# A change to a kernel

A Trainium2 kernel in Tile. Each change is traced through the code before it is run; then its result is given, and at the end why.

## The inputs

From the reference program:

~~~python
kernel_name = 'mk_adj_preln_d2_adj_128_641b36'
def setup_inputs(seed: int = 0):
    np.random.seed(seed)
    _w = jnp.asarray
    def _rec_inputs():
        import jax
        import jax.numpy as jnp
        _gk = jax.random.key(seed)
        x = -0.003407 + 1.001 * jax.random.normal(jax.random.fold_in(_gk, 1), (3327, 128), jnp.float32)
        _a = jax.random.bernoulli(jax.random.fold_in(_gk, 2), 0.00961827, (3327, 3327))
        _a = jnp.logical_or(_a, jnp.swapaxes(_a, -1, -2))
        _a = jnp.logical_or(_a, jnp.eye(3327, dtype=bool))
        _af = _a.astype(jnp.float32)
        _af = _af * jax.random.uniform(jax.random.fold_in(_gk, 3), (3327, 3327), jnp.float32, 0.05, 1)
        adj = _af
        return x, adj
    x, adj = _rec_inputs()
    def _L0_gnn_setup():
        import jax, jax.numpy as jnp
        import numpy as np
        N = 1024
        IN_DIM = 128
        OUT_DIM = 128
        HEADS = 4
        def _gatv2_head(x, A_shape, w1, w2, a, Wlin):
            x1 = x @ w1
            x2 = x @ w2
            E = jax.nn.leaky_relu(x1[:, None, :] + x2[None, :, :], negative_slope=0.01)
            s = E @ a
            s = jnp.tanh(s / 8.0) * 8.0
            s = jnp.exp(s) * A_shape
            s = s / jnp.sum(s, axis=-1, keepdims=True)
            out = s @ x @ Wlin.T
            return jax.nn.leaky_relu(out, negative_slope=0.01)
        key = jax.random.key(seed)
        ks = jax.random.split(key, 7)
        x = jax.random.normal(ks[0], (N, IN_DIM), dtype=jnp.float32)
        A_shape = jax.random.uniform(ks[1], (N, N), dtype=jnp.float32)
        w1 = jax.random.normal(ks[2], (HEADS, IN_DIM, OUT_DIM), dtype=jnp.float32)
        w2 = jax.random.normal(ks[3], (HEADS, IN_DIM, OUT_DIM), dtype=jnp.float32)
        a = jax.random.normal(ks[4], (HEADS, OUT_DIM), dtype=jnp.float32)
        Wlin = jax.random.normal(ks[5], (HEADS, OUT_DIM, IN_DIM), dtype=jnp.float32) * (1.0 / np.sqrt(IN_DIM))
        w = jax.random.normal(ks[6], (OUT_DIM * HEADS, OUT_DIM), dtype=jnp.float32)
        return {'x': x, 'A_shape': A_shape, 'w1': w1, 'w2': w2, 'a': a, 'Wlin': Wlin, 'w': w}
    _L0_gnn_all = _L0_gnn_setup()
    _L0_gnn_in = {k: v for k, v in _L0_gnn_all.items() if k in ('w1', 'w2', 'a', 'Wlin', 'w', )}
    del _L0_gnn_all
    def _L1_gnn_setup():
        import jax, jax.numpy as jnp
        import numpy as np
        N = 8192
        IN_DIM = 128
        OUT_DIM = 128
        EDGE_P = 0.002
        key = jax.random.key(seed)
        k1, k2, k3, k4 = jax.random.split(key, 4)
        H = jax.random.normal(k1, (N, IN_DIM), dtype=jnp.float32)
        A = (jax.random.uniform(k2, (N, N)) < EDGE_P).astype(jnp.float32)
        limit = np.sqrt(6.0 / (IN_DIM + OUT_DIM)).astype(np.float32)
        W = jax.random.uniform(k3, (OUT_DIM, IN_DIM), minval=-limit, maxval=limit, dtype=jnp.float32)
        bound = 1.0 / np.sqrt(IN_DIM)
        b = jax.random.uniform(k4, (OUT_DIM,), minval=-bound, maxval=bound, dtype=jnp.float32)
        return {'H': H, 'A': A, 'W': W, 'b': b}
    _L1_gnn_all = _L1_gnn_setup()
    _L1_gnn_in = {k: v for k, v in _L1_gnn_all.items() if k in ('W', 'b', )}
    del _L1_gnn_all
    return {
        "x": x,
        "adj": adj,
        "L0_gnn_w1": _L0_gnn_in["w1"],
        "L0_gnn_w2": _L0_gnn_in["w2"],
        "L0_gnn_a": _L0_gnn_in["a"],
        "L0_gnn_Wlin": _L0_gnn_in["Wlin"],
        "L0_gnn_w": _L0_gnn_in["w"],
        "L1_gnn_W": _L1_gnn_in["W"],
        "L1_gnn_b": _L1_gnn_in["b"],
    }
~~~

## The kernel

This version passes the check below. Parts that the changes do not touch are left out, as marked.

~~~python
from contextlib import ExitStack
import concourse.bass as bass
import concourse.tile as tile
from concourse import mybir
from concourse.bass import ds
from concourse.masks import make_identity
from concourse._compat import with_exitstack
F32 = mybir.dt.float32
AF = mybir.ActivationFunctionType
OP = mybir.AluOpType
AX = mybir.AxisListType
PSUM = bass.MemoryType.PSUM
P = 128
# ... lines 14 to 16 left out
BANK = 512
def _inv_sqrt(nc, pool, out, v):
# ... lines 19 to 26 left out
    nc.vector.tensor_scalar(q, q, -0.5, 1.5, op0=OP.mult, op1=OP.add)
    nc.vector.tensor_mul(out, r, q)
def _norm_relu(nc, pool, out, x):
    _, nb, d = x.shape
    big = [P, nb, d]
    tot = pool.tile([P, nb], F32, name="ln_tot")
    nc.vector.tensor_reduce(tot, x, AX.X, OP.add)
    mean = pool.tile([P, nb], F32, name="ln_mean")
    nc.vector.tensor_scalar(mean, tot, 1.0 / d, None, op0=OP.mult)
    nc.vector.tensor_sub(out, x, mean[:, :, None].to_broadcast(big))
    sq = pool.tile(big, F32, name="ln_sq")
    nc.scalar.activation(sq, out, AF.Square)
    sqs = pool.tile([P, nb], F32, name="ln_sqs")
    nc.vector.tensor_reduce(sqs, sq, AX.X, OP.add)
    var = pool.tile([P, nb], F32, name="ln_var")
    nc.vector.tensor_scalar(var, sqs, 1.0 / d, EPS, op0=OP.mult, op1=OP.add)
    rstd = pool.tile([P, nb], F32, name="ln_rstd")
    _inv_sqrt(nc, pool, rstd, var)
    nc.vector.scalar_tensor_tensor(out, out, 0.0, rstd[:, :, None].to_broadcast(big), op0=OP.max, op1=OP.mult)
# ... lines 46 to 48 left out
EXTRA = 40
HALF = 64
OVT = 3
FOUND = 2
FEAT = 64
BODY = 648
ROW = FEAT + BODY + FEAT
PROJ = 133
COLS = 645
WIDE = 712
WORK = 133
def _dense_layer0(tc, nc, x, adj, w1, w2, a, wlin, w, x_sb, ident):
    NP, D = x.shape
    H = w1.shape[0]
    NB = NP // P
    BIG = [P, NB, D]
    parts, at = [], 0
    while at < NP:
        width = 2 * BANK if NP - at > 3 * BANK else NP - at
        parts.append((at, width))
        at += width
# ... lines 70 to 73 left out
    with ExitStack() as l0:
        res = l0.enter_context(tc.tile_pool(name="d_res", bufs=1))
        h_sb = res.tile(BIG, F32, name="d_h")
        hT = res.tile([P, NP], F32, name="d_hT")
        x2T = res.tile([P, H, NP], F32, name="d_x2T")
        w1_sb = res.tile([P, H, D], F32, name="d_w1")
        wlinT = res.tile([P, H, D], F32, name="d_wlinT")
        w_sb = res.tile([P, H, D], F32, name="d_w")
        aT = res.tile([P, H], F32, name="d_aT")
        lin = res.tile([P, H, P], F32, name="d_lin")
        sel = res.tile([P, H, 63], F32, name="d_sel")
        nc.scalar.dma_start(w1_sb, w1.rearrange("h k d -> k h d"))
        nc.scalar.dma_start(w_sb, w.rearrange("(h k) d -> k h d", k=P))
        with tc.tile_pool(name="d_pre", bufs=1) as pre, tc.tile_pool(
            name="d_pre_ps", bufs=4, space=PSUM
        ) as pre_ps:
# ... lines 90 to 96 left out
            for h in range(H):
                nc.tensor.transpose(pt[:, h, :], wlin_sb[:, h, :], ident)
            nc.vector.tensor_copy(wlinT, pt)
            pt = pre_ps.tile([P, H, P], F32, name="d_pre_t")
            nc.tensor.transpose(pt[:, 1, :H], a_sb, ident[:H, :H])
            nc.vector.tensor_copy(aT, pt[:, 1, :H])
            nc.vector.tensor_scalar(lin, aT[:, :, None].to_broadcast([P, H, P]), SLOPE, None, op0=OP.mult)
            nc.vector.memset(sel, 0.0)
            nc.vector.tensor_scalar(sel[:, :, 31], aT, 1.0 - SLOPE, None, op0=OP.mult)
            _norm_relu(nc, pre, h_sb, x_sb)
            for b0 in range(0, NB, 4):
                n = min(4, NB - b0)
                pt = pre_ps.tile([P, 4, P], F32, name="d_pre_t")
                for k in range(n):
                    nc.tensor.transpose(pt[:, k, :], h_sb[:, b0 + k, :], ident)
                nc.vector.tensor_copy(hT[:, b0 * P:(b0 + n) * P], pt[:, :n, :].rearrange("p a b -> p (a b)"))
                for h in range(H):
                    px = pre_ps.tile([P, BANK], F32, name="d_pre_x")
                    nc.tensor.matmul(px[:, :n * P], w2_sb[:, h, :], hT[:, b0 * P:(b0 + n) * P], start=True, stop=True)
                    nc.scalar.copy(x2T[:, h, b0 * P:(b0 + n) * P], px[:, :n * P])
# ... lines 117 to 124 left out
        with tc.For_i(0, NB, 1) as ib:
            adjb = blk.tile([P, NP], F32, name="d_adjb")
# ... lines 127 to 138 left out
            nc.vector.tensor_scalar(bias, pp[:, :H], SLOPE / CAP, None, op0=OP.mult)
            outT = blk.tile([P, H, P], F32, name="d_outT")
            for h in range(H):
                s = spool.tile([P, NP], F32, name="d_s")
                for c0, width in parts:
                    chunks = [(o, min(BANK, width - o)) for o in range(0, width, BANK)]
                    ps = ps_sc.tile([P, 3, BANK], F32, name="d_ps")
                    for c, (o, n) in enumerate(chunks):
                        nc.tensor.matmul(ps[:, c, :n], lin[:, h, :], x2T[:, h, c0 + o:c0 + o + n], start=True, stop=False)
                    for m in range(32):
                        rs = []
                        for g in range(4):
                            r = rpool.tile([P, 3 * BANK - 256], F32, name="d_r")
                            rs.append(r)
                            u = x1T[:, h, 32 * g + m:32 * g + m + 1]
                            src = x2T[:, h, c0:c0 + width]
                            if g == 1:
                                nc.scalar.activation(r[:, :width], src, AF.Relu, bias=u, scale=1.0)
                            else:
                                nc.vector.tensor_scalar(r[:, :width], src, u, 0.0, op0=OP.add, op1=OP.max)
                        for c, (o, n) in enumerate(chunks):
                            for g in range(4):
                                nc.tensor.matmul(
                                    ps[32 * g:32 * g + 32, c, :n],
                                    sel[:, h, 31 - m:63 - m],
                                    rs[g][:, o:o + n],
# ... lines 165 to 167 left out
                    for c, (o, n) in enumerate(chunks):
                        nc.scalar.activation(s[:, c0 + o:c0 + o + n], ps[:, c, :n], AF.Tanh,
                                             bias=bias[:, h:h + 1], scale=1.0 / CAP)
                nc.scalar.activation(s, s, AF.Exp, scale=CAP)
                tot = tpool.tile([P, 1], F32, name="d_tot")
                nc.vector.scalar_tensor_tensor(s, s, 1.0, adjb, op0=OP.mult, op1=OP.mult, accum_out=tot)
# ... lines 174 to 176 left out
                for j0 in range(0, NB, 4):
                    n = min(4, NB - j0)
                    pt = ps_tr.tile([P, 4, P], F32, name="d_tr")
                    for k in range(n):
                        nc.tensor.transpose(pt[:, k, :], s[:, (j0 + k) * P:(j0 + k + 1) * P], ident)
# ... lines 182 to 190 left out
                nc.vector.tensor_scalar(o1, po[:, 0, :], inv, None, op0=OP.mult)
                o2 = tpool.tile([P, P], F32, name="d_o2")
                nc.vector.scalar_tensor_tensor(o2, o1, SLOPE, o1, op0=OP.mult, op1=OP.max)
                pq = ps_tr.tile([P, 4, P], F32, name="d_tr")
                nc.tensor.transpose(pq[:, 0, :], o2, ident)
# ... lines 196 to 200 left out
def _sparse_layers(tc, nc, x, adj, w1, w2, a, wlin, w, gw, gb, gb_sb, gwT, x_sb, dinv, flag, ident, out):
    NP, D = x.shape
    H = w1.shape[0]
    NB = NP // P
    BIG = [P, NB, D]
    SEG = NP // 64
    NT = 32
    NG = 9
    WT = 8
    NW = NT // WT
    LATE = 1
    with ExitStack() as l0:
        res = l0.enter_context(tc.tile_pool(name="res", bufs=1))
        dram = l0.enter_context(tc.tile_pool(name="dram", bufs=1, space=bass.MemoryType.DRAM))
        tables = [dram.tile([(NP + 1) * ROW], F32, name=f"table{k}") for k in range(2)]
        hT_d = dram.tile([P, NP], F32, name="hT_d")
        xn_d = dram.tile([NP, D], F32, name="xn_d")
        part1_d = dram.tile([D, NP], F32, name="part1_d")
        part2_d = dram.tile([D, NP], F32, name="part2_d")
        NS = -(-NB // 4)
        TURN = NP * P + HALF
        AT_d = dram.tile([NB * TURN], F32, name="AT_d")
# ... lines 223 to 232 stand in the diff
        hoff = res.tile([P, 2], F32, name="hoff")
        lower = res.tile([P, P], F32, name="lower")
        first = res.tile([P, 16], F32, name="first")
        rowid = res.tile([P, 1], F32, name="rowid")
        pa = l0.enter_context(tc.tile_pool(name="pa", bufs=1))
        pb = l0.enter_context(tc.tile_pool(name="pb", bufs=2))
        pat = l0.enter_context(tc.tile_pool(name="pat", bufs=3))
        ph = l0.enter_context(tc.tile_pool(name="ph", bufs=2))
        pr = l0.enter_context(tc.tile_pool(name="pr", bufs=2))
        pv = l0.enter_context(tc.tile_pool(name="pv", bufs=1))
        pe_ = l0.enter_context(tc.tile_pool(name="pe", bufs=1))
        ps_tr = l0.enter_context(tc.tile_pool(name="ps_tr", bufs=2, space=PSUM))
        ps_z = l0.enter_context(tc.tile_pool(name="ps_z", bufs=2, space=PSUM))
        ps_s = l0.enter_context(tc.tile_pool(name="ps_s", bufs=1, space=PSUM))
        ps_a = l0.enter_context(tc.tile_pool(name="ps_a", bufs=1, space=PSUM))
        ones = pv.tile([P, D], F32, name="xn")
# ... lines 249 to 262 stand in the diff
        nc.gpsimd.affine_select(tmask, tmask, [[8, 16]], OP.is_ge, 0.0, base=7, channel_multiplier=-1)
        nc.gpsimd.affine_select(qmask, ones[:, :8], [[-16, 8]], OP.is_ge, 0.0, base=0, channel_multiplier=1)
# ... lines 265 to 270 stand in the diff
            return ps_tr.tile([P, 4, P], F32, name="tr").rearrange("p a b -> p (a b)")
        def inv_root(y, v):
            n = v.shape[1]
            yi, vi = y.bitcast(mybir.dt.int32), v.bitcast(mybir.dt.int32)
            nc.vector.tensor_scalar(yi, vi, 1, None, op0=OP.arith_shift_right)
            nc.vector.tensor_scalar(yi, yi, -1.0, float(0x5F3759DF), op0=OP.mult, op1=OP.add)
            yield
            q = pb.tile([P, n], F32, name="q")
            for _ in range(3):
                nc.vector.tensor_mul(q, y, y)
                nc.vector.scalar_tensor_tensor(q, q, -0.5, v, op0=OP.mult, op1=OP.mult)
                nc.vector.scalar_tensor_tensor(y, q, 1.5, y, op0=OP.add, op1=OP.mult)
                yield
        def finished(b):
            return max(0, 4 * (b // 4) - 2)
        def load(b):
            blks[b].adjb = pa.tile([P, NP], F32, name="adjb")
            nc.sync.dma_start(blks[b].adjb, adj[b * P:(b + 1) * P, :])
        def prep(b, k):
            adjb = blks[b].adjb
            csum = pb.tile([P, 6], F32, name="csum")
            sums = [4]
            deg = pb.tile([P, 1], F32, name="deg")
            yield
            def tables_step(j0):
                n = min(4, NB - j0)
                pt = ps_tr.tile([P, 4, P], F32, name="tr")
                for q in range(n):
                    nc.tensor.transpose(pt[:, q, :], adjb[:, (j0 + q) * P:(j0 + q + 1) * P], ident)
                at = pat.tile([P, 4, P], F32, name="at") if b else blks[0].at[j0 // 4 % 4]
                nc.scalar.copy(at[:, :n, :], pt[:, :n, :])
                at0 = b * TURN + j0 * P * P
                eng = nc.scalar if b else nc.sync
                eng.dma_start(AT_d[at0:at0 + n * P * P].rearrange("(b p c) -> p b c", p=P, c=P), at[:, :n, :])
                js = range(min(n, finished(b) - j0))
                if len(js):
                    known.append(known_step(j0, js, at))
            def known_step(j0, js, at):
                assert all(blks[j0 + q].closed for q in js)
                pq = bank()
                for q in js:
                    nc.tensor.matmul(pq[:, :P], x_sb[:, j0 + q, :], at[:, q, :], start=(q == 0), stop=(q == js[-1]))
                yield
                if j0 == 0:
                    k.part1 = pb.tile([P, P], F32, name="part1", bufs=1)
                    nc.scalar.copy(k.part1, pq[:, :P])
# ... lines 317 to 321 left out
            def known_on():
                known[:] = [f for f in known if next(f, "end") != "end"]
            SOME = 8 + 4 * 32
            cand = pb.tile([P, 2, SOME + 4 * 32], F32, name="cand", bufs=1)
# ... lines 326 to 332 left out
            part = NP // 4
            for sgm in range(64):
                if sgm % 32 == 0:
                    codes = pa.tile([P, 2, part], mybir.dt.uint16, name="codes")
                    for i in range(2):
                        c0 = (sgm // 16 + i) * part
                        nc.vector.scalar_tensor_tensor(codes[:, i], adjb[:, c0:c0 + part], 0.0, code[:, c0:c0 + part],
                                                       op0=OP.not_equal, op1=OP.mult, accum_out=csum[:, sgm // 16 + i:sgm // 16 + i + 1])
                        lo, hi = max(c0, b * P), min(c0 + part, (b + 1) * P)
                        if lo < hi:
                            diag = pb.tile([P, P], F32, name="lq", bufs=1)[:, :hi - lo]
                            mine = codes[:, i, lo - c0:hi - c0]
                            nc.vector.scalar_tensor_tensor(diag, mine, -1.0, ident[:, lo - b * P:hi - b * P], op0=OP.mult, op1=OP.mult,
                                                           accum_out=csum[:, sums[0]:sums[0] + 1])
                            nc.vector.tensor_tensor(mine, mine, diag, OP.add)
# ... lines 348 to 358 left out
                    tables_step(tab_at)
                    tab_at += 4
            while tab_at < NB or known:
                known_on()
                if tab_at < NB:
                    tables_step(tab_at)
                    tab_at += 4
                yield
            k.turned = True
            if b:
                k.hTb = pb.tile([P, P], F32, name="hTb")
                nc.sync.dma_start(k.hTb, hT_d[:, b * P:(b + 1) * P])
            hTb = k.hTb
# ... lines 372 to 378 stand in the diff
                top = lists[:, 8 * r:8 * r + 8]
                nc.vector.max(top, flat)
                yield
                if 8 * r + 8 < 2 * SLOTS + EXTRA:
                    nc.vector.match_replace(out=flat, in_to_replace=top, in_values=flat, imm_value=0.0)
                yield
            for r in range(SLOTS // 4):
                yield from select(r)
            lq = pb.tile([P, 4, 8, 16], F32, name="lq", bufs=1)
            nc.vector.tensor_tensor(lq, modsel.rearrange("p (q s) -> p q s", q=8)[:, None].to_broadcast([P, 4, 8, 16]),
                                    lists[:, :64].rearrange("p (c s) -> p c s", c=4)[:, :, None, :].to_broadcast([P, 4, 8, 16]), OP.mult)
            yield
            yield
            yield
            pm = bank()
            for c in range(4):
                nc.tensor.matmul(pm[:, 16 * c:16 * c + 16], lq[:, c].rearrange("p q s -> p (q s)"), tmask, start=True, stop=True)
            yield
            idx = pb.tile([P, NW, 16], mybir.dt.int32, name="idx")
# ... lines 398 to 407 stand in the diff
            dv = pb.tile([P, 3], F32, name="dv", bufs=4)
            nc.vector.tensor_scalar(dv[:, 1:2], deg, 1.0, 1e-30, op0=OP.add, op1=OP.max)
            nc.vector.tensor_scalar(dv[:, 2:], deg, 1.0, 0.0, op0=OP.add, op1=OP.is_gt)
            k.dv = dv
            yield
            ext = lists[:, 64:]
            some = pb.tile([P, EXTRA], F32, name="some")
            cnt = pb.tile([P, 1], F32, name="cnt")
# ... lines 416 to 421 stand in the diff
            nc.tensor.matmul(pm[:, :1], lower, cnt, start=True, stop=True)
            yield
            nc.vector.tensor_sub(ext[:, 40:41], hoff[:, :1], pm[:, :1])
            end = pb.tile([P, 1], F32, name="end")
            nc.vector.tensor_sub(end, ext[:, 40:41], cnt)
            yield
            lsum = pb.tile([P, 1], F32, name="lsum")
            nc.vector.tensor_reduce(lsum, lists[:, :64 + EXTRA], AX.X, OP.add)
            miss = pb.tile([P, 1], F32, name="miss")
            nc.vector.tensor_reduce(miss, csum[:, :sums[0]], AX.X, OP.add)
            nc.vector.tensor_tensor(miss, lsum, miss, OP.not_equal)
            nc.vector.tensor_add(flag, flag, miss)
# ... lines 434 to 471 stand in the diff
            yield
            pm = bank()
            nc.tensor.matmul(pm, hTb, w1_sb.rearrange("p h d -> p (h d)"), start=True, stop=True)
            x1b = pb.tile([P, H * D], F32, name="x1b")
            nc.scalar.copy(x1b, pm)
            yield
            pm = bank()
            for h in range(H):
                nc.tensor.matmul(pm[:, h * P:(h + 1) * P], w1_sb[:, h, :], hTb, start=True, stop=True)
            x1n = pb.tile([P, H, P], F32, name="x1n")
            nc.scalar.activation(x1n, pm[:, :H * P].rearrange("p (h i) -> p h i", h=H), AF.Copy, scale=-1.0)
            pmx = pb.tile([P, 16, H], F32, name="pmx")
            nc.vector.tensor_tensor(pmx, tmask[:, :, None].to_broadcast([P, 16, H]),
                                    p_all[:, b, None, :H].to_broadcast([P, 16, H]), OP.mult)
            yield
            yield
            pm = bank()
            nc.tensor.matmul(pm[:, :16 * H], modsel, pmx.rearrange("p t h -> p (t h)"), start=True, stop=True)
            pex = pb.tile([P, 16, H], F32, name="pex")
            nc.scalar.copy(pex, pm[:, :16 * H].rearrange("p (t h) -> p t h", h=H))
            k.x1b, k.x1n, k.pex = x1b, x1n, pex
            yield
        def rows_in():
            state["turn"] += 1
            return pgs[state["turn"] % 4].tile([P, WT, WIDE], F32, name="g")
        def gather(b, hb, w):
            k = blks[b]
            tab = tables[b % 2].rearrange("(r u) -> r u", u=1)
            if w == NW:
                if b + hb == 0:
                    state["over"] = pe_.tile([P, OVT, WIDE], F32, name="ge")
                    nc.vector.memset(state["over"][HALF:, FOUND:], 0.0)
                g, n, at = state["over"], FOUND, k.idxo[:, hb]
                rows = b * P + HALF * hb
                c0, n0 = (0, FEAT + COLS) if hb == 0 else (FEAT, BODY + FEAT)
# ... lines 507 to 520 stand in the diff
            assert blks[b].turned
            tab, of = tables[b % 2], AT_d[b * TURN:(b + 1) * TURN]
            nc.sync.dma_start(tab[FEAT + BODY:FEAT + BODY + NP * ROW].rearrange("(p r c) -> p r c", p=P, c=ROW)[:, :, :2 * FEAT],
# ... lines 524 to 530 stand in the diff
            for hp in range(2):
                z = ps_z.tile([P, 2, BANK], F32, name="z")
# ... lines 533 to 542 stand in the diff
                        slot()
# ... lines 544 to 549 stand in the diff
                                            k.x1n[:, 2 * hp:2 * hp + 2, r0:r0 + 32, None].to_broadcast([P, 2, 32, 16]), OP.max)
# ... lines 551 to 562 stand in the diff
            f0 = k.f0[hb]
            nt, nk, nm = (WT, 4, 2) if w < NW else (OVT, OVT, 1)
            ssb = ph.tile([P, BANK], F32, name="ssb", bufs=1)
            nc.scalar.copy(ssb[:, :nk * P], s[:, :nk * P])
# ... lines 567 to 573 stand in the diff
            for q in range(nk):
                nc.tensor.transpose(pt[:, q, :], ssb[:, q * P:(q + 1) * P], ident)
            yield
            sc = pb.tile([P, WT, H], F32, name="sc")
            nc.vector.tensor_tensor(sc[:, :nt].rearrange("p (m k) h -> p m k h", m=nm),
                                    pt.rearrange("p k (h m) -> p m k h", m=32)[:, :nm, :nk],
                                    g[:, :, f0 + D:f0 + D + H].rearrange("p (m k) h -> p m k h", m=nm), OP.add)
            nc.vector.tensor_add(sc[:, :nt], sc[:, :nt], k.pex[:, 8 * hb:8 * hb + 8] if w < NW else
                                 k.ex[:, OVT * hb:OVT * hb + OVT, 42:42 + H])
            yield
            yield
            th = pb.tile([P, WT, H], F32, name="th")
            nc.scalar.activation(th[:, :nt], sc[:, :nt], AF.Tanh, scale=1.0 / CAP)
            pe = pb.tile([P, WT, H], F32, name="pe")
            nc.scalar.activation(pe[:, :nt], th[:, :nt], AF.Exp, scale=CAP)
            yield
            yield
            if w == 0:
                k.ag = ps_a.tile([P, 2, 256], F32, name="ag")
            ag = k.ag
            if w < NW:
                wt = pv.tile([P, WT, H, 8], F32, name="wt", bufs=2)
                nc.vector.tensor_tensor(wt, pe[:, :, :, None].to_broadcast([P, WT, H, 8]),
                                        wq[:, :, None, :].to_broadcast([P, WT, H, 8]), OP.mult)
# ... lines 598 to 602 left out
                for t in range(WT):
                    u, cg = t // 4, t % 4
                    nc.tensor.matmul(ag[32 * cg:32 * cg + 32, u, :WORK], wt[:, t].rearrange("p h q -> p (h q)"),
                                     g[:, t, f0:f0 + WORK], start=(w == 0 and t < 4), stop=False, skip_group_check=True)
                allow("g")
                return
            am = pb.tile([P, OVT, HALF], F32, name="am", bufs=1)
            wo = pv.tile([P, OVT, 8, H, 8], F32, name="wo")
            for t in range(OVT):
                nc.vector.scalar_tensor_tensor(am[:, t, :], code[:, :HALF], k.ex[:, OVT * hb + t, 41:42], g[:, t, BODY * hb:BODY * hb + HALF],
                                               op0=OP.is_equal, op1=OP.mult)
                nc.vector.tensor_tensor(wo[:, t], pe[:, t, None, :, None].to_broadcast([P, 8, H, 8]),
                                        am[:, t].rearrange("p (g q) -> p g q", q=8)[:, :, None, :].to_broadcast([P, 8, H, 8]), OP.mult)
                yield
            yield
            yield
            yield
# ... lines 620 to 627 stand in the diff
            ag, b = k.ag, k.b
            yield
            rec = pv.tile([P, 2], F32, name="rec")
            nc.vector.reciprocal(rec, ag[:, :, WORK - 1])
            yield
            yield
            agn = pv.tile([P, 2, D], F32, name="agn")
            for u in range(2):
                nc.scalar.activation(agn[:, u, :], ag[:, u, :D], AF.Copy, scale=rec[:, u:u + 1])
            yield
            yield
            yield
            pt = ps_tr.tile([P, 4, P], F32, name="tr")
            for u in range(2):
                nc.tensor.transpose(pt[:, u, :], agn[:, u, :], ident)
            if hb == 0:
                k.agT = pv.tile([P, 16, H, 8], F32, name="agT")
            nc.scalar.copy(k.agT[:, 8 * hb:8 * hb + 8].rearrange("p t h q -> p (t h q)"), pt[:, :2].rearrange("p a b -> p (a b)"))
# ... lines 646 to 654 left out
            nc.scalar.copy(outT, po)
            yield
            nc.vector.scalar_tensor_tensor(outT, outT, SLOPE, outT, op0=OP.mult, op1=OP.max)
# ... lines 658 to 665 left out
            st = pb.tile([P, 1], F32, name="st")
            nc.vector.scalar_tensor_tensor(xn, x_sb[:, b, :], 1.0, py[:, 0, :], op0=OP.mult, op1=OP.add, accum_out=st)
            nc.vector.tensor_scalar(st, st, -1.0 / D, None, op0=OP.mult)
# ... lines 669 to 672 left out
            nc.scalar.activation(cen, xn, AF.Relu, bias=st, scale=1.0)
            nc.scalar.activation(sq, xn, AF.Square, bias=st, scale=1.0, accum_out=k.dv[:, :1])
# ... lines 675 to 677 left out
            nc.tensor.transpose(pt[:, 0, :], cen, ident)
            nc.scalar.copy(sq, pt[:, 0, :])
            nc.vector.tensor_scalar(k.dv[:, :1], k.dv[:, :1], 1.0 / D, EPS, op0=OP.mult, op1=OP.add)
            yield
            rs = pb.tile([P, 2], F32, name="rs")
            yield from inv_root(rs, k.dv[:, :2])
            nc.vector.tensor_mul(dinv[:, b:b + 1], rs[:, 1:], k.dv[:, 2:])
# ... lines 685 to 688 left out
            nc.vector.scalar_tensor_tensor(cen, ph1[:, 0, :], rs[:, :1], gb_sb, op0=OP.mult, op1=OP.add)
            yield
            nc.scalar.activation(x_sb[:, b, :], cen, AF.Copy, scale=dinv[:, b:b + 1])
            k.closed = True
            yield
        blks = []
        for b in range(NB):
            k = Blk()
            k.f0 = FEAT, 0
            k.g, k.b, k.ready, k.turned, k.closed = {}, b, False, False, False
            blks.append(k)
        NCODE = 20
        NLIST = 42
        NPREP = 72
        SLOTP = 6 * 2 * NG
        AHEAD = 0.5
        preps = [prep(b, blks[b]) for b in range(NB)]
# ... lines 706 to 712 stand in the diff
                while done[b] < NPREP and b * NPREP + done[b] < upto:
                    if next(preps[b], "end") == "end":
                        done[b] = NPREP
                    else:
                        done[b] += 1
                        assert done[b] < NPREP
        def fetch():
            while state["fetched"] < len(fetches):
                b, hb, w = fetches[state["fetched"]]
                kind = "ge" if b < NB and w == NW else "g"
                if state[kind] == 0 or (b < NB and not blks[b].ready):
                    return
                state[kind] -= 1
                if b == NB:
# ... lines 727 to 731 left out
                state["fetched"] += 1
        def allow(kind):
            state[kind] += 1
# ... lines 735 to 739 left out
        def arrived(k, hb, w):
            while any(q[0] is k and q[1:3] == (hb, w) for q in queue):
                issue()
        def slot():
            state["slot"] += 1
            t = state["slot"] / SLOTP
            for todo in (tails, ends):
                todo[:] = [f for f in todo if next(f, "end") != "end"]
# ... lines 748 to 750 left out
            if state["early"] is not None and next(state["early"], "end") == "end":
                state["early"] = None
        PIECE = 11
        PAIR = 2
        BEGUN = 12
        strips = {}
        early = {s: range(finished(4 * s), finished(4 * s) + BEGUN) for s in (1, 2, 3) if finished(4 * s) + BEGUN < NB - 3}
        def columns(v, part):
            at = 0
            while at < len(part):
                s, j = part[at]
                n = 1
                while n < 4 and at + n < len(part) and part[at + n] == (s, j + n):
                    n += 1
                for b in range(4 * s, min(4 * s + 4, NB)):
                    a0 = b * TURN + j * P * P
                    c0 = (b - 4 * s) * P
                    yield v[:, at:at + n, c0:c0 + P], AT_d[a0:a0 + n * P * P].rearrange("(j p i) -> p j i", p=P, i=P)
                at += n
        def strip(part):
# ... lines 771 to 775 left out
            for at, key in enumerate(part):
                strips[key] = v[:, at]
        def begin():
            work = [(s, j) for s in early for j in early[s]]
# ... lines 780 to 782 left out
            thirds = pa.tile([P, NP], F32, name="adjb")[:, :3 * PAIR * BANK].rearrange("p (k j i) -> p k j i", k=3, j=PAIR)
# ... lines 784 to 792 left out
            for i, (s, j) in enumerate(work):
                assert blks[j].closed
                if j == early[s][0]:
                    po = bank()
                nc.tensor.matmul(po, x_sb[:, j, :], thirds[:, i // PAIR % 3, i % PAIR], start=(j == early[s][0]), stop=(j == early[s][-1]))
                if i % PAIR == PAIR - 1:
                    bring(i // PAIR + 3)
                if j == early[s][-1]:
                    part2 = pv.tile([P, H, P], F32, name="outT").rearrange("p h i -> p (h i)")
                    nc.scalar.copy(part2, po)
                    nc.sync.dma_start(part2_d[:, 4 * s * P:4 * s * P + BANK], part2)
                for _ in range(4):
                    yield
        def first_column(s):
            return early[s][-1] + 1 if s in early else finished(4 * s)
        def strip_in(s):
            n = min(4, NB - 4 * s)
            r0 = pr.tile([P, 2, BANK], F32, name="r0").rearrange("p k (b d) -> p k b d", b=4)[:, :, :n]
            r1 = pr.tile([P, 2, BANK], F32, name="r1").rearrange("p k (b d) -> p k b d", b=4)[:, :, :n]
            rows = slice(4 * s * P, (4 * s + n) * P)
# ... lines 813 to 815 left out
            if s in early:
                nc.sync.dma_start(r0[:, 1], part2_d[:, rows].rearrange("p (b i) -> p b i", b=n))
            return n, rows, r0, r1
        def strip_out(s, po, n, rows, r0, r1):
            ot, t, xo = r0[:, 1], r1[:, 1], r0[:, 0]
            po = po[:, :n * P].rearrange("p (b i) -> p b i", b=n)
            if s in early:
                nc.vector.tensor_add(ot, po, ot)
            if finished(4 * s):
                nc.vector.tensor_add(ot, ot if s in early else po, r1[:, 0])
            elif s not in early:
                nc.scalar.copy(ot, po)
# ... lines 828 to 830 left out
            for k in range(n):
                nc.tensor.transpose(pt[:, k, :], ot[:, k, :], ident)
            nc.vector.tensor_add(t, pt[:, :n, :], x_sb[:, 4 * s:4 * s + n, :])
            nc.vector.tensor_tensor(t, t, dinv[:, 4 * s:4 * s + n, None].to_broadcast([P, n, D]), OP.mult)
            nc.vector.scalar_tensor_tensor(xo, t, 0.0, xo, op0=OP.max, op1=OP.add)
# ... lines 836 to 841 left out
        def layer1():
            ending, sums, ins = [], {}, {}
            for i, (s, j) in enumerate(work):
# ... lines 845 to 847 left out
                if s not in sums:
                    sums[s] = ps_z.tile([P, 2, BANK], F32, name="z")[:, 0]
# ... lines 850 to 855 left out
                ending[:] = [f for f in ending if next(f, "end") != "end"]
# ... lines 857 to 863 left out
        fetches = [(b, hb, w) for b in range(NB) for hb in range(2) for w in range(NW + 1)] + [(NB, 0, i) for i in range(len(pieces))]
        with tc.tile_pool(name="pre", bufs=1) as pre, ExitStack() as images:
            lent = pe_.tile([P, OVT, WIDE], F32, name="ge").rearrange("p t c -> p (t c)")[:, :16 * P]
            blks[0].at = list(lent.rearrange("p (i k c) -> p i k c", i=4, k=4)[:, i] for i in range(4))
            lent = [pr.tile([P, 2, BANK], F32, name=name) for name in ("r0", "r1", "r0", "r1")]
# ... lines 869 to 881 left out
            nc.scalar.dma_start(a_bc, a[None, :, :].to_broadcast([P, H, D]))
            nc.scalar.dma_start(w1_sb, w1.rearrange("h k d -> k h d"))
            rq3 = pre.tile([P, 8, 16], F32, name="rq3")
            nc.gpsimd.affine_select(rq3, ones[:, :1].to_broadcast([P, 8, 16]), [[-1, 8], [-8, 16]], OP.is_equal, 0.0,
                                    base=0, channel_multiplier=1)
            rq = pre.tile([P, 8], F32, name="rq")
            nc.vector.tensor_reduce(rq, rq3, AX.X, OP.add)
            nc.vector.tensor_copy(modsel.rearrange("p (q s) -> p q s", q=8), rq[:, :, None].to_broadcast([P, 8, 16]))
            mean = pre.tile([P, NB, 2], F32, name="mean")
            wa = pre.tile([P, 3 * H], F32, name="wa")
            zero = pre.tile([32, ROW // 4], F32, name="zero")
            nc.vector.memset(zero, 0.0)
            nc.sync.dma_start(AT_d.rearrange("(b s) -> b s", b=NB)[:, NP * P:], zero[:NB, :HALF])
            nc.sync.dma_start(tables[0][NP * ROW:].rearrange("(k u) -> k u", k=4), zero[:4])
            nc.sync.dma_start(tables[1][NP * ROW:].rearrange("(k u) -> k u", k=4), zero[:4])
            def norm(b0, n):
# ... lines 898 to 902 left out
                nc.vector.tensor_scalar(var, mean[:, b0:b0 + n, 1], EPS, None, op0=OP.add)
                neg = pre.tile([P, n], F32, name=f"neg{b0}")
                nc.vector.tensor_scalar(neg, mean[:, b0:b0 + n, 0], -1.0, None, op0=OP.mult)
# ... lines 906 to 909 left out
                for k in range(n):
                    if b0:
                        nc.gpsimd.tensor_scalar(cen[:, k], x_sb[:, b0 + k], neg[:, k:k + 1], 0.0, op0=OP.add, op1=OP.max)
                    else:
                        nc.scalar.activation(cen[:, k], x_sb[:, b0 + k], AF.Relu, bias=neg[:, k:k + 1], scale=1.0)
                return cen, rstd
            def weights_of_scores():
                nc.vector.tensor_mul(prod, w2_sb, a_bc)
                nc.vector.tensor_reduce(wa[:, :H], prod, AX.X, OP.add)
# ... lines 919 to 932 left out
            def turn(i):
# ... lines 934 to 954 left out
                px = ps_a.tile([P, 2, 256], F32, name="ag")[:, 0, :12 * H].rearrange("p (k c) -> p k c", k=4)
# ... lines 956 to 1025 left out
        pgs = [l0.enter_context(tc.tile_pool(name=f"pg{i}", bufs=1)) for i in range(4)]
        with tc.manual_schedule():
# ... lines 1028 to 1030 left out
            rs = {}
# ... lines 1032 to 1055 left out
def _dense_layer1(tc, nc, adj, gb_sb, gwT, x_sb, dinv, ident, out):
    NP = adj.shape[0]
    NB = NP // P
    D = gwT.shape[1]
    BIG = [P, NB, D]
    with ExitStack() as l1:
        res = l1.enter_context(tc.tile_pool(name="res1", bufs=1))
# ... lines 1063 to 1118 left out
):
    nc = tc.nc
    NP, D = x.shape
    NB = NP // P
    BIG = [P, NB, D]
    const = ctx.enter_context(tc.tile_pool(name="const", bufs=1))
    ident = const.tile([P, P], F32, name="ident")
# ... lines 1126 to 1132 left out
    with tc.tile_pool(name="chk", bufs=1) as chk, tc.tile_pool(name="chk_ps", bufs=1, space=PSUM) as chk_ps:
        one = chk.tile([P, 1], F32, name="one")
        nc.vector.memset(one, 1.0)
        pf = chk_ps.tile([1, 1], F32, name="chk_f")
        nc.tensor.matmul(pf, flag, one, start=True, stop=True)
# ... lines 1138 to 1171 left out
~~~

## The check

Each version is built for the chip and then run in the instruction-level simulator with its race detector on. The run must end, and the outputs must be finite and agree with the reference within bounds. A version can fail by a data race, a semaphore race, a deadlock, NaN or inf, wrong values, a read of memory that it has not written, or a refusal by the build. The simulator fills memory that was never written with NaN and refuses most reads of bytes that still belong to an earlier tile. Tile gives a tile its slot at its first write; tiles of one tag take their slots in the order in which the code first writes them, while other ready work may be reordered; a deadlock over slots is found when the kernel is built.

## Change 1, to the kernel above

~~~diff
--- before.py
+++ after.py
@@ -223,10 +223,11 @@
         w1_sb = res.tile([P, H, D], F32, name="w1_sb")
         wlinT = res.tile([P, H, D], F32, name="wlinT")
         w_sb = res.tile([P, H, D], F32, name="w_sb")
-        sel = res.tile([P, H, 63], F32, name="sel")
+        sel = res.tile([P, H, 33], F32, name="sel")
         p_all = res.tile([P, NB, 2 * H], F32, name="p_all")
         code = res.tile([P, NP], mybir.dt.uint16, name="code")
-        epos = res.tile([P, 2 * OVT], F32, name="epos")
+        epos = res.tile([P, 2 * FOUND], F32, name="epos")
+        rolled = res.tile([P, P], F32, name="rolled")
         tmask = res.tile([P, 16], F32, name="tmask")
         modsel = res.tile([P, P], F32, name="modsel")
         qmask = res.tile([P, 8], F32, name="qmask")
@@ -249,14 +250,14 @@
         nc.vector.memset(ones, 1.0)
         nc.vector.memset(flag, 0.0)
         nc.gpsimd.iota(code, [[-1, NP]], base=NP, channel_multiplier=0, allow_small_or_imprecise_dtypes=True)
-        nc.gpsimd.iota(epos, [[-P, 2 * OVT]], base=2 * NP, channel_multiplier=-1, allow_small_or_imprecise_dtypes=True)
+        nc.gpsimd.iota(epos, [[-P, 2 * FOUND]], base=2 * NP, channel_multiplier=-1, allow_small_or_imprecise_dtypes=True)
         nc.gpsimd.iota(first[:, :8], [[8, 8]], base=0, channel_multiplier=0, allow_small_or_imprecise_dtypes=True)
         nc.gpsimd.iota(first[:, 8:], [[0, 8]], base=FEAT, channel_multiplier=0, allow_small_or_imprecise_dtypes=True)
         nc.vector.tensor_scalar(first, first, float(NP * ROW), None, op0=OP.add)
         nc.gpsimd.iota(rowid, [[0, 1]], base=0, channel_multiplier=1, allow_small_or_imprecise_dtypes=True)
-        nc.vector.tensor_scalar(hoff[:, :1], rowid, float(HALF), float(OVT * P), op0=OP.is_ge, op1=OP.mult)
+        nc.vector.tensor_scalar(hoff[:, :1], rowid, float(HALF), float(FOUND * P), op0=OP.is_ge, op1=OP.mult)
         nc.vector.tensor_scalar(hoff[:, 1:], hoff[:, :1], float(FOUND * P), None, op0=OP.add)
-        nc.vector.tensor_scalar(rowid, hoff[:, :1], -HALF / (OVT * P), rowid, op0=OP.mult, op1=OP.add)
+        nc.vector.tensor_scalar(rowid, hoff[:, :1], -HALF / (FOUND * P), rowid, op0=OP.mult, op1=OP.add)
         for down in (hoff, rowid):
             nc.vector.tensor_scalar(down, down, -1.0, float(NP), op0=OP.mult, op1=OP.add)
         nc.gpsimd.affine_select(tmask, ones[:, :16], [[-8, 16]], OP.is_ge, 0.0, base=0, channel_multiplier=1)
@@ -265,6 +266,8 @@
         nc.gpsimd.affine_select(qmask, qmask, [[16, 8]], OP.is_ge, 0.0, base=15, channel_multiplier=-1)
         nc.gpsimd.affine_select(lower, ones, [[1, P]], OP.is_gt, 0.0, base=0, channel_multiplier=-1)
         nc.gpsimd.affine_select(lower[:, HALF:], lower[:, HALF:], [[0, HALF]], OP.is_ge, 0.0, base=-HALF, channel_multiplier=1)
+        for c in range(2):
+            nc.vector.tensor_copy(rolled[:, c * HALF:(c + 1) * HALF], ident[:, (1 - c) * HALF:(2 - c) * HALF])
         class Blk:
             pass
         def bank():
@@ -372,7 +375,7 @@
             nc.scalar.activation(adjb, adjb, AF.Copy, accum_out=deg)
             if 0 < b < NB - 1:
                 load(b + 1)
-            lists = pb.tile([P, 64 + 46], F32, name="lists")
+            lists = pb.tile([P, 64 + 51], F32, name="lists")
             k.lists = lists
             flat = cand[:, :, :SOME]
             def select(r):
@@ -398,10 +401,6 @@
             nc.vector.scalar_tensor_tensor(idx, pm[:, :64].rearrange("p (c t) -> p c t", c=4), -float(ROW),
                                            first[:, None, :].to_broadcast([P, NW, 16]), op0=OP.mult, op1=OP.add)
             k.idx = idx
-            k.qv = pb.tile([P, 16 * NW, 8], mybir.dt.bfloat16, name="qv")
-            big = [P, 16 * NW, 8]
-            nc.vector.scalar_tensor_tensor(k.qv, pm[:, :64, None].to_broadcast(big), 0.0, qmask[:, None, :].to_broadcast(big),
-                                           op0=OP.is_gt, op1=OP.mult)
             yield
             for r in range(SLOTS // 4, SLOTS // 4 + EXTRA // 8):
                 yield from select(r)
@@ -416,6 +415,8 @@
             nc.vector.tensor_scalar(some, ext[:, :EXTRA], 0.0, None, op0=OP.is_gt, op1=OP.add, accum_out=cnt)
             nc.scalar.copy(ext[:, 41:42], rowid)
             nc.scalar.copy(ext[:, 42:42 + H], p_all[:, b, H:])
+            nc.scalar.copy(ext[:, 46:47], rowid)
+            nc.scalar.copy(ext[:, 47:47 + H], p_all[:, b, :H])
             yield
             yield
             pm = bank()
@@ -434,38 +435,40 @@
             nc.vector.tensor_tensor(miss, end, hoff[:, 1:], OP.is_lt)
             nc.vector.tensor_add(flag, flag, miss)
             yield
-            oi = pb.tile([P, 2 * OVT * P], F32, name="oi")
-            places = [t.rearrange("p (c e) -> p c e", c=2)[:, :, :FOUND * P] for t in (oi, code[:, :2 * OVT * P])]
-            own = oi.rearrange("p (c u e) -> p c u e", c=2, e=HALF)[:, :, 2 * FOUND:]
-            for u in range(2):
-                nc.scalar.activation(own[:, :, u], ident.rearrange("p (c e) -> p c e", c=2), AF.Copy, scale=1.0 - u)
-            nc.vector.tensor_scalar(places[0], places[1], ext[:, 40:41], None, op0=OP.is_le)
-            yield
-            nc.vector.scalar_tensor_tensor(places[0], places[1], end, places[0], op0=OP.is_gt, op1=OP.mult)
+            oi = pb.tile([P, 2 * FOUND * P], F32, name="oi")
+            nc.vector.tensor_scalar(oi, code[:, :2 * FOUND * P], ext[:, 40:41], None, op0=OP.is_le)
+            yield
+            nc.vector.scalar_tensor_tensor(oi, code[:, :2 * FOUND * P], end, oi, op0=OP.is_gt, op1=OP.mult)
             k.oi = oi
             yield
             yield
             yield
             pm = bank()
             ex_ps = pm[:, :2 * OVT * 46].rearrange("p (t c) -> p t c", c=46)
-            for t in range(2 * OVT):
-                nc.tensor.matmul(ex_ps[:, t, :], oi[:, t * P:(t + 1) * P], ext, start=True, stop=True)
+            for c in range(2):
+                for t in range(FOUND):
+                    nc.tensor.matmul(ex_ps[:, OVT * c + t, :], oi[:, (FOUND * c + t) * P:(FOUND * c + t + 1) * P], ext[:, :46],
+                                     start=True, stop=True)
+                nc.tensor.matmul(ex_ps[:, OVT * c + FOUND, :], rolled if c else ident, ext[:, 5:51], start=True, stop=True)
             yield
             ex = pb.tile([P, 2 * OVT, 46], F32, name="ex")
             nc.scalar.copy(ex, ex_ps)
             yield
-            rel = pb.tile([P, 2 * OVT], F32, name="rel")
-            nc.vector.tensor_sub(rel, epos, ex[:, :, 40])
-            big = [P, 2 * OVT, EXTRA]
+            found = ex.rearrange("p (c t) u -> p c t u", c=2)[:, :, :FOUND]
+            rel = pb.tile([P, 2, FOUND], F32, name="rel")
+            nc.vector.tensor_sub(rel, epos.rearrange("p (c t) -> p c t", c=2), found[:, :, :, 40])
+            big = [P, 2 * FOUND, EXTRA]
             hit = pb.tile(big, F32, name="lq", bufs=1)
-            nc.vector.tensor_tensor(hit, rel[:, :, None].to_broadcast(big), code[:, None, :EXTRA].to_broadcast(big), OP.is_equal)
-            yield
-            nc.vector.tensor_mul(hit, hit, ex[:, :, :EXTRA])
-            hits = pb.tile([P, 2 * OVT], F32, name="hits")
+            nc.vector.tensor_tensor(hit, rel.rearrange("p c t -> p (c t)")[:, :, None].to_broadcast(big),
+                                    code[:, None, :EXTRA].to_broadcast(big), OP.is_equal)
+            yield
+            hit_v = hit.rearrange("p (c t) u -> p c t u", c=2)
+            nc.vector.tensor_mul(hit_v, hit_v, found[:, :, :, :EXTRA])
+            hits = pb.tile([P, 2 * FOUND], F32, name="hits")
             nc.vector.tensor_reduce(hits, hit, AX.X, OP.add)
-            idxo = pb.tile([P, 2, OVT], mybir.dt.int32, name="idxo")
+            idxo = pb.tile([P, 2, FOUND], mybir.dt.int32, name="idxo")
             for c in range(2):
-                nc.vector.tensor_scalar(idxo[:, c], hits[:, c * OVT:(c + 1) * OVT], -float(ROW), float(NP * ROW + FEAT * c),
+                nc.vector.tensor_scalar(idxo[:, c], hits[:, c * FOUND:(c + 1) * FOUND], -float(ROW), float(NP * ROW + FEAT * c),
                                         op0=OP.mult, op1=OP.add)
             k.idxo, k.ex = idxo, ex
             k.ready = True
@@ -507,14 +510,12 @@
                 nc.sync.dma_start(g[:HALF, FOUND, :n0], tables[b % 2][:NP * ROW].rearrange("(r c) -> r c", c=ROW)[rows:rows + HALF, c0:c0 + n0])
             else:
                 g, n, at = rows_in(), WT, k.idx[:, w, WT * hb:WT * hb + WT]
-            whole = (b, hb, w) in ((0, 0, 0), (0, 0, 1), (0, 0, 2), (0, 0, 3), (0, 0, NW), (0, 1, 0), (0, 1, 1), (0, 1, 2), (0, 1, 3), (0, 1, NW))
-            bound = {} if whole else dict(bounds_check=NP * ROW - 1, oob_is_err=False)
             def one(t):
                 lo, hi = (0, FEAT + COLS) if hb == 0 else (0, BODY + FEAT)
                 if w < NW:
                     lo, hi = (8 * t, hi) if hb == 0 else (0, BODY + 8 * t + 8)
                 return nc.gpsimd.indirect_dma_start(out=g[:, t, lo:hi], out_offset=None, in_=tab,
-                                                    in_offset=bass.IndirectOffsetOnAxis(ap=at[:, t:t + 1], axis=0), **bound)
+                                                    in_offset=bass.IndirectOffsetOnAxis(ap=at[:, t:t + 1], axis=0))
             queue.extend((k, hb, w, partial(one, t)) for t in range(n))
             k.g[hb, w] = g
         def weights(b):
@@ -524,7 +525,7 @@
                               of[FEAT:].rearrange("(p r c) -> p r c", p=P, c=P))
             nc.sync.dma_start(tab[:FEAT].rearrange("(p c) -> p c", p=16), of[:FEAT].rearrange("(p c) -> p c", p=16))
         def stage_z(k, hb, m, slot):
-            n = 4 * P if m < 8 else OVT * P
+            n = 4 * P if m < 8 else FOUND * P
             arrived(k, hb, m // 2)
             g = k.g[hb, m // 2]
             out = []
@@ -533,10 +534,13 @@
                 r = pr.tile([P, 2, BANK], F32, name=f"r{hp}")
                 for i in range(2):
                     h = 2 * hp + i
+                    c0 = k.f0[hb] + PROJ + h * D
                     for q in range(n // P):
-                        nc.tensor.matmul(z[:, i, q * P:(q + 1) * P], g[:, m % 2 * 4 + q, k.f0[hb] + PROJ + h * D:k.f0[hb] + PROJ + (h + 1) * D], ident,
+                        nc.tensor.matmul(z[:, i, q * P:(q + 1) * P], g[:, m % 2 * 4 + q, c0:c0 + D], ident,
                                          is_transpose=True, start=(q == 0 or m < 8), stop=(m < 8), skip_group_check=True)
                     if m == 8:
+                        nc.tensor.matmul(z[:, i, n:n + HALF], g[:HALF, FOUND, c0:c0 + D], ident[:HALF, :HALF],
+                                         is_transpose=True, start=False, stop=False, skip_group_check=True)
                         nc.tensor.matmul(z[:, i, :n], k.x1b[:, h * D:(h + 1) * D], k.oi[:, hb * n:(hb + 1) * n],
                                          start=False, stop=True, skip_group_check=True)
                     if i == 0:
@@ -544,6 +548,8 @@
                 slot()
                 if m == 8:
                     nc.scalar.activation(r[:, :, :n], z[:, :, :n], AF.Relu)
+                    nc.vector.tensor_tensor(r[:, :, n:n + HALF], z[:, :, n:n + HALF],
+                                            k.x1n[:, 2 * hp:2 * hp + 2, HALF * hb:HALF * hb + HALF], OP.max)
                 else:
                     r0 = HALF * hb + 32 * (m % 2)
                     nc.vector.tensor_tensor(r.rearrange("p h (i s) -> p h i s", s=16), z.rearrange("p h (i s) -> p h i s", s=16),
@@ -551,12 +557,14 @@
                 out.append(r)
             return out
         def stage_r(k, hb, m, rs):
-            n = 4 * P if m < 8 else OVT * P
+            n = 4 * P if m < 8 else FOUND * P + HALF
             at = m % 2
-            if at == 0:
-                k.s = ps_s.tile([P, BANK], F32, name="s")
+            if state["scores"] is None:
+                state["scores"] = ps_s.tile([P, BANK], F32, name="s")
+                nc.vector.memset(state["scores"], 0.0)
+            k.s = state["scores"]
             for h in range(H):
-                nc.tensor.matmul(k.s[32 * h:32 * h + 32, :n], sel[:, h, 31 - at:63 - at], rs[h // 2][:, h % 2, :n],
+                nc.tensor.matmul(k.s[32 * h:32 * h + 2, :n], sel[:, h, 31 - at:33 - at], rs[h // 2][:, h % 2, :n],
                                  start=(at == 0), stop=(at == 1 or m == 8))
         def finish(k, hb, w):
             g, s = k.g.pop((hb, w)), k.s
@@ -567,7 +575,7 @@
             if w < NW:
                 wq = pb.tile([P, WT, 8], F32, name="wq")
                 diag = bass.AP(g.tensor, g.offset + BODY * hb, [list(g.ap[0]), [WIDE + 8, 8], [1, 8]])
-                nc.vector.tensor_tensor(wq, diag, k.qv[:, 16 * w + WT * hb:16 * w + WT * hb + WT], OP.mult)
+                nc.vector.tensor_tensor(wq, diag, qmask[:, None, :].to_broadcast([P, WT, 8]), OP.mult)
             yield
             yield
             pt = ps_tr.tile([P, 4, P], F32, name="tr")
@@ -620,8 +628,9 @@
             yield
             for t in range(OVT):
                 for u in range(2):
-                    nc.tensor.matmul(ag[:, u, :WORK], wo[:, t, 4 * u:4 * u + 4].rearrange("p g h q -> p (g h q)"),
-                                     g[:, t, f0:f0 + WORK], start=False, stop=(t == OVT - 1), skip_group_check=True)
+                    own = slice(0, P) if t < FOUND else slice(32 * u, 32 * u + 32)
+                    nc.tensor.matmul(ag[:, u, :WORK], wo[own, t, 4 * u:4 * u + 4].rearrange("p g h q -> p (g h q)"),
+                                     g[own, t, f0:f0 + WORK], start=False, stop=(t == OVT - 1), skip_group_check=True)
             allow("ge")
             tails.append(close(k, hb))
         def close(k, hb):
@@ -706,7 +715,7 @@
         queue = deque()
         done = [0] * NB
         state = {"slot": 0, "fetched": 0, "g": 4, "ge": 1}
-        state["early"], state["turn"] = None, -1
+        state["early"], state["turn"], state["scores"] = None, -1, None
         ends, tails = [], []
         def advance(upto):
             for b in range(NB):
~~~

### Trace

1. The hunks, in order.
- `res`: `sel` narrows from 63 to 33 columns, `epos` from 6 to 4; new `rolled` [128, 128].
- Constants: `epos` iota, `hoff[:, :1]` and `rowid` use FOUND (2) in place of OVT (3).
- Two VectorE copies fill `rolled` from `ident`.
- `lists` grows from 110 to 115 columns.
- `k.qv` removed.
- Two ScalarE copies into `ext[:, 46:47]` and `ext[:, 47:51]`.
- `oi` shrinks to 512 columns; six matmuls into `ex_ps` regrouped; `rel`, `hit`, `hits`, `idxo` cover FOUND tiles.
- `gather`: `bounds_check` removed.
- `stage_z`: n = 256 at m = 8, one added 64-row transpose into tag `z`, one added VectorE max into `r`.
- `stage_r`: n = 320 at m = 8, one lasting tile of tag `s` with a memset, two-partition outputs.
- `finish`: `wq` uses `qmask`.
- Overflow matmuls into `ag` take partitions `own`.
- `state["scores"]` starts as None.

2. `sel`. H is 4 and NP is 3328 (26 blocks, the padding lines are left out). The reader takes `sel[:, h, 31 - at:33 - at]`: columns 31:33 at at = 0 and 30:32 at at = 1, inside 33. The lines that fill this `sel` are left out. The vector lands in output row at, as it did with `31 - at:63 - at`.

3. Constants. `hoff[:, :1]` is 0 or 256, `hoff[:, 1:]` 256 or 512, then both become NP minus that. `rowid` = p − 64/256·256 = p − 64 for the upper half, exact. `code[c]` = NP − c, so `oi` column c is 1 where end < NP − c <= `ext[:, 40]`: lower rows take places 0 to 255, upper rows 256 to 511. `stage_z` reads `k.oi[:, hb * n:(hb + 1) * n]` with n = 256, the same ranges. `epos[p, t]` = 2NP − 128t − p for t = 0..3 matches place 128t + p, and `FOUND * c + t` orders `oi`, `rel` and `hits` alike.

4. `ext`. It has 51 columns: 0:40 from `select`, 40 from `tensor_sub`, 41:46 and 46:51 from the copies, all before the matmuls. The own tile multiplies `ext[:, 5:51]`, so `ex` column j holds ext column j + 5: column 41 is `rowid` (46), columns 42:46 are `p_all[:, b, :H]`. Does that differ from the old `p_all[:, b, H:]`? At m = 8 the matmul adds `x1b` through `oi` into z before the Relu. The own tile now takes max(z, −x1), which is relu(z + x1) − x1, the form of the m < 8 tiles, and those add `pex`, built from `p_all[:, b, None, :H]`. The switch to `:H` follows the form.

5. `rolled`. Columns 0:64 are `ident[:, 64:128]`, so output row j < 64 takes ext row j + 64: the upper half for c = 1. For c = 0 `ident` gives rows 0..63. Rows 64..127 hold the other half's finite values. `ex_ps` spans 276 columns of one bank and each matmul has start and stop, so nothing accumulates.

6. `stage_z` at m = 8. Per i, its own bank: q = 0 starts and writes columns 0:128, q = 1 writes 128:256, the new transpose writes 256:320, and the `x1b` matmul adds onto 0:256. The Trainium skill, PSUM — Partial Sum Buffer, states that a starting matmul clears the written-bits of the whole bank on the quadrants it writes, that later matmuls overwrite where clear, and that an fp32 transpose sets its bits. So 256:320 is overwritten, not added. Both operands start at partition 0 with 64 rows; `g[:HALF, FOUND, :n0]` is written by the sync DMA, n0 = 709 or 712, and the last c0 + D is 64 + 133 + 512 = 709 (hb = 0) or 645 (hb = 1). Is the 64-row transpose a different row tile writing the same bank? It starts at row 0 and shares array rows 0..63 with its 128-row neighbours. The ScalarE Relu on `z[:, :, :n]` and the VectorE max on `z[:, :, n:n + HALF]` read one bank; both are in one PSUM tile, where Tile serialises two engines on a bank. The max has one PSUM input.

7. The lasting `s`. The memset writes all 128 × 512 before any read. At at = 0 the matmul starts on partitions 32h, 32h + 1, clearing that quadrant and writing row 0 and zeros in row 1; at = 1 adds. Rows 2..31 stay zero. At m = 8 only 320 columns are written, while `finish` copies nk·P = 384: columns 320:384 hold finite scores from m = 6, 7. After the transpose they belong to partitions 64..127 of t = 2, pass through Tanh and Exp, and the `own` slice never reads them. One tile under `bufs=1` asks for one slot; the copy into `ssb` and the next start are ordered as accesses to one tile, and the order of emission is unchanged.

8. Removed `bounds_check` and `qv`. An empty slot has code 0, so `idx` = NP·ROW + 8t (hb = 0) or NP·ROW + 64 (hb = 1). For hb = 0 the read covers 709 − 8t elements and ends at NP·ROW + 709; for hb = 1, t = 7, it ends at 64 + 712 = 776 = ROW, the last element of `(NP + 1) * ROW`. `idxo` gives 709 and 64 + 712 likewise. That row is zeroed by `tables[k][NP * ROW:]` from `zero[:4]`, 4 × 194 = 776. The `diag` weight of an empty slot is then zero: column 9t + j of the zero row region for hb = 0, 648 + 8t + j < 656 + 8t for hb = 1, both freshly gathered. The mask in `qv` is replaced by these zeros. The zeroing is traced in `pre`, before the gathers on the same DRAM tiles.

9. The `own` matmuls. At t = 2, u = 0 uses partitions 0:32 and u = 1 uses 32:64. Values: `am[p, 2]` is one-hot at column p, so groups 0..3 come from p < 32 and groups 4..7 from 32..63; the slices lose nothing. Placement: `ag` is `[P, 2, 256]` fp32, 2048 bytes, one bank, so `ag[:, 0]` and `ag[:, 1]` share it on all four quadrants. The Trainium skill, TensorE: Matmul & The Clock Gate, states that the row tile follows the operands' start partition and that matmuls on distinct row groups run concurrently. These two sit at rows 0 and 32, back to back in the loop, with no yield between. The PSUM page states that different row tiles cannot access one bank at the same time and that software must order them. They write disjoint columns, 0:133 and 256:389, so no data dependency links them, and Tile gives two TensorE writes queue order only. Before the change both used rows 0:128. This is an unordered pair on one bank, first met at b = 0, hb = 0, w = NW.

10. Remaining points. SBUF: `rolled` adds 512 bytes, while `qv` (2 KiB over two slots) and 256 columns of `oi` go. The left-out schedule lines are unchanged by the diff; yields in `prep` keep their count.

11. Weighing. Steps 2 to 8 close on values, bounds and written memory. Step 9 stays open and holds on every schedule: the row-0 and row-32 matmuls write the bank of `ag` with nothing but queue order. The forecast is a PSUM bank conflict reported by the race detector at the first overflow `finish`; a refusal of the pair at build time ranks second.

Verdict before the run: it fails with a data race (chance of passing: 22 in 100).

### Result

The version failed with a data race.

~~~text
PsumBankConflict: PSUM bank conflict (core 0): PE WRITE(ag_1170) and the earlier PE WRITE(ag_1170) both use PSUM bank 7, partitions 0-31, and nothing orders them: the earlier instruction is PE instruction #466 and engine PE is only synchronized with PE instructions through #440. PSUM collision: two Tensor Engine matmuls from different row tiles (stationary operands at SBUF partitions 0 and 32, tiling mode 32x128) write the same PSUM bank quadrant (partitions 0-127 and 0-127) without ordering. The PE array runs different row tiles of one tiling mode concurrently; on trn2 this is NRT error 1004 (PSUM_COLLISION) at 4 or more fp32 columns per matmul and silently wrong sums at 1-2 columns.
Prior Instruction I-1701 :  PE Matmult out=[dt.float32@ag_1170_set:[[512, 128], [1, 133]]] in=[dt.float32@ge_806_set+1488:[[2136, 32], [1, 133]], dt.float32@wo_1629_set+512:[[768, 32], [1, 128]]] start_tensor_calc=False stop_tensor_calc=True tile_size=(32, 128) tile_position=(0, 0) 
Current Instruction I-1702 :  PE Matmult out=[dt.float32@ag_1170_set+256:[[512, 128], [1, 133]]] in=[dt.float32@ge_806_set+69840:[[2136, 32], [1, 133]], dt.float32@wo_1629_set+25216:[[768, 32], [1, 128]]] start_tensor_calc=False stop_tensor_calc=True tile_size=(32, 128) tile_position=(32, 0)  update:S[PE_49]+=2
~~~

## Trying a fix

Step 9 of the trace found this fault: I-1701 and I-1702 are its u = 0 and u = 1 matmuls into `ag_1170`, at tile positions (0, 0) and (32, 0), sharing PSUM bank 7. Both need one row tile; `own` can take rows 0:64 for either `u`.

~~~diff
--- before.py
+++ after.py
@@ -629,5 +629,5 @@
             for t in range(OVT):
                 for u in range(2):
-                    own = slice(0, P) if t < FOUND else slice(32 * u, 32 * u + 32)
+                    own = slice(0, P if t < FOUND else HALF)
                     nc.tensor.matmul(ag[:, u, :WORK], wo[own, t, 4 * u:4 * u + 4].rearrange("p g h q -> p (g h q)"),
                                      g[own, t, f0:f0 + WORK], start=False, stop=(t == OVT - 1), skip_group_check=True)
~~~

Both own-tile matmuls now start at row 0 with 64 rows, sharing rows with the 128-row matmuls before them, as the added transpose in `stage_z` does. The extra 32 rows bring zeros: `am` is one-hot by partition, and the groups of the other `u` stay empty there. No tile or space total changes. Wrong values from the empty-slot reads or the lasting `s` could still show, since the run stopped before comparing outputs; that risk is moderate. Chance of passing: 83 in 100.

The patched version passed the check.

The run confirms that both `own` matmuls in one row tile end the bank conflict, with outputs within bounds; the patched version was not run on a chip. The patch cures the fault. It keeps the own tile off partitions 64 to 127 and gives up the 32-row slices. One row tile is not the only cure that the rule allows, as "Both need one row tile" suggests: a wait that orders the two matmuls would also meet it. No other printed place needs the same mending. The change's other hunks passed only together.

## Why change 1 failed

The deciding rule is in the Trainium skill, PSUM — Partial Sum Buffer: different row tiles may not write one bank at the same time, and software must order them. Before the change both matmuls read all 128 partitions of `wo` and `g`, one row tile, so program order protected them.

A chip can meet the same fault: the same page reports error 1004 from 4 fp32 columns per matmul, and each of these writes 133 (not run on a chip).

The trace in hindsight. Step 9 decided it, with the real cause.

Step 8 has one false number: "column 9t + j". `diag` steps `WIDE + 8`, so it is 8t + j, and the zero-weight conclusion stands. Step 8 also missed that `weights` rewrites the first 64 elements of the zero row; they come from the zeroed `HALF` pad of `AT_d`.

Steps 2 and 4 rested on left-out lines (the fill of `sel`, `SLOTS`), step 10 on the schedule. The build refusal ranked second in step 11 did not occur. The patched version keeps step 6's 64-row transpose, which settles that doubt for the simulator only.

To carry over. When a change narrows matmul operands to partition slices with different starts, check whether matmuls at different row positions write the same PSUM bank and quadrant with no wait to order them. Disjoint columns and queue order do not separate them when they are in one tiling mode.
